# Cross-attention over four separately normalised context groups, output projection and residual

A Trainium2 kernel in raw Bass, and a series of changes to it. Each change is traced through the code, then its result is given.

`project_context` multiplies the context by per-group K and V weights, using high and low float32r parts in three passes, and stores the results in `kT` and the `v_*_rows` tensors. Sync loads raw pieces, scalar and vector split them, PE multiplies, and sync stores from the double-buffered `k_out` and `v_out`. `attend` then runs 80 units (16 batches by 5 channel blocks) as a software pipeline of slots with eight steps each. A unit passes through `queries`, `scores` with maxima and sums, `transpose_lse`, transposed scores with `values`, and `output` with `add_output`, spread over six slots. Rings of three hold the packed operands, the single bank `m_ps` is shared by queries, transposes and outputs, and counting semaphores order all engines and DMA queues.

## The inputs

The reference program's inputs, by name, type and shape:

~~~text
x: float32 [16, 512, 640]
ctx_2048: float32 [16, 512, 1024]
L0_xattn_to_q_w: float32 [640, 640]
L0_xattn_to_k_w: float32 [1024, 640]
L0_xattn_to_v_w: float32 [1024, 640]
L0_xattn_to_k_object_w: float32 [1024, 640]
L0_xattn_to_v_object_w: float32 [1024, 640]
L0_xattn_to_k_others_w: float32 [1024, 640]
L0_xattn_to_v_others_w: float32 [1024, 640]
L0_xattn_to_k_ip_w: float32 [1024, 640]
L0_xattn_to_v_ip_w: float32 [1024, 640]
L0_xattn_to_out_w: float32 [640, 640]
L0_xattn_to_out_b: float32 [640]
~~~

## The kernel

This version passes the check below.

~~~python
from contextlib import ExitStack
import concourse.bass as bass
from concourse import mybir
ALU = mybir.AluOpType
ACT = mybir.ActivationFunctionType
AX_X = mybir.AxisListType.X
F32 = mybir.dt.float32
F32R = mybir.dt.float32r
BF16 = mybir.dt.bfloat16
BATCH = 16
TOK = 512
CH = 640
CTX = 1024
HD = 32
P = 128
QC = CH // P
CC = CTX // P
HPU = P // HD
N_TXT, N_OBJ, N_OTH = 77, 4, 4
SMALL = N_TXT + N_OBJ + N_OTH
N_IP = TOK - SMALL
REST = P - SMALL
GROUPS = 4
SCALE = float(HD) ** -0.5
HI, LO = 0, 1
PASSES = ((HI, HI), (HI, LO), (LO, HI))
IPN = TOK - SMALL + 1
TXT_B = 4
REST_B = 8
N_TXT_RUNS = BATCH // TXT_B
N_REST_RUNS = BATCH // REST_B
RUN_OBJ = N_TXT_RUNS
RUN_OTH = RUN_OBJ + 1
RUN_REST = RUN_OTH + 1
RUN_IP = RUN_REST + N_REST_RUNS
RUNS = RUN_IP + BATCH
RAW = 4
WS = 3
def v_tiles(n):
    return [(a, min(P, n - a)) for a in range(0, n, P)]
def wait(eng, sem, value):
    if isinstance(value, int) and value <= 0:
        return
    eng.wait_ge(sem, value)
def project_context(nc, d):
    with ExitStack() as ctx:
        def sb(name, shape, dt):
            return ctx.enter_context(nc.sbuf_tensor(name, shape, dt))
        def sem(name):
            return ctx.enter_context(nc.semaphore(name))
        w = sb("w_split", [P, WS, 2, CC, CH], F32R)
        c = sb("ctx_split", [P, 2, 2, CC, IPN], F32R)
        raw = sb("raw", [P, RAW, CH], F32)
        k_out = sb("k_out", [P, 2, 2, TOK], F32R)
        v_out = sb("v_out", [P, 2, CH], F32)
        k_ps = ctx.enter_context(nc.psum_tensor("k_ps", [P, 2, 512], F32))
        v_ps = ctx.enter_context(nc.psum_tensor("v_ps", [P, 2, 2, 512], F32))
        raw_in = [sem(f"raw_in{r}") for r in range(RAW)]
        piece_hi = sem("piece_hi")
        piece_lo = sem("piece_lo")
        k_acc = sem("k_acc")
        k_hi = sem("k_hi")
        k_lo = sem("k_lo")
        v_acc = sem("v_acc")
        v_sb = sem("v_sb")
        k_stored = [sem(f"k_stored{r}") for r in range(2)]
        v_stored = [sem(f"v_stored{r}") for r in range(2)]
        W_ORDER = [("k_txt", 0, -1), ("v_txt", 1, -1), ("k_obj", 2, 0), ("v_obj", 0, RUN_OBJ - 1),
                   ("k_oth", 1, RUN_OBJ - 1), ("v_oth", 2, RUN_OBJ), ("k_ip", 0, RUN_OBJ), ("v_ip", 1, RUN_OTH)]
        SLOT = {name: slot for name, slot, _ in W_ORDER}
        def group_of(run):
            return ("txt" if run < RUN_OBJ else "obj" if run < RUN_OTH else "oth" if run < RUN_REST else
                    "rest" if run < RUN_IP else "ip")
        def width(run):
            return {"txt": TXT_B * N_TXT, "obj": BATCH * N_OBJ, "oth": BATCH * N_OTH, "rest": REST_B * REST,
                    "ip": IPN}[group_of(run)]
        def k_blocks(run):
            return 0 if group_of(run) == "rest" else QC
        def tiles(run):
            if group_of(run) == "ip":
                return [(P * (t + 1) - SMALL + 1, P) for t in range(TOK // P - 1)]
            return v_tiles(width(run))
        k_base, v_base, lots = [0], [0], []
        for run in range(RUNS):
            k_base.append(k_base[-1] + k_blocks(run))
            v_base.append(v_base[-1] + len(tiles(run)))
        lots += [("w", "k_txt"), ("c", 0), ("w", "v_txt")]
        for run in range(RUNS - 1):
            lots += [("c", run + 1)] + [("w", name) for name, _, after in W_ORDER if after == run]
        LOT = {lot: n for n, lot in enumerate(lots)}
        def pieces_upto(kind, which):
            return CC * (LOT[(kind, which)] + 1)
        def ready(run):
            need = [pieces_upto("c", run)]
            g = "ip" if group_of(run) == "rest" else group_of(run)
            need += [pieces_upto("w", f"v_{g}")] + [pieces_upto("w", f"k_{g}")] * (k_blocks(run) > 0)
            return max(need)
        PER_TURN = 2
        TURNS = (BATCH - PER_TURN) // PER_TURN
        D_PIECE, D_K, D_V = PER_TURN * CC, PER_TURN * QC, PER_TURN * len(tiles(RUN_IP))
        def ctx_src(run0, i, n):
            g, rows = group_of(run0), slice(n * P, (n + 1) * P)
            if g == "ip":
                return d["ctxT"][run0 - RUN_IP + PER_TURN * i, rows, TOK - IPN:TOK]
            if g == "txt":
                return d["ctxT_txt"][rows, run0 * width(0):(run0 + 1) * width(0)]
            if g == "rest":
                return d["ctxT_rest"][rows, (run0 - RUN_REST) * width(run0):(run0 - RUN_REST + 1) * width(run0)]
            return d[f"ctxT_{g}"][rows, :]
        def in_turns(eng, one_run):
            for run in range(RUN_IP):
                one_run(run, 0)
            with eng.Fori(0, TURNS) as i:
                for run in range(RUN_IP, RUN_IP + PER_TURN):
                    one_run(run, i)
            for run in range(RUNS - PER_TURN, RUNS):
                one_run(run, 0)
        block = ctx.enter_context(nc.Block())
        @block.sync
        def _(sp):
            def load(k0, i, src):
                wait(sp, piece_lo, k0 - RAW + 1 + D_PIECE * i)
                sp.dma_start(raw[:, k0 % RAW, 0:src.shape[-1]], src).then_inc(raw_in[k0 % RAW], 16)
            def load_w(name):
                for n in range(CC):
                    load(CC * LOT[("w", name)] + n, 0, d[name][n * P:(n + 1) * P, :])
            load_w("k_txt")
            for n in range(CC):
                load(CC * LOT[("c", 0)] + n, 0, ctx_src(0, 0, n))
            load_w("v_txt")
            def store_k(run0, i, m):
                k0, g, n = k_base[run0] + m, group_of(run0), width(run0)
                wait(sp, k_lo, k0 + 1 + D_K * i)
                for part in (HI, LO):
                    rows = slice(m * P, (m + 1) * P)
                    if g == "ip":
                        dst = d["kT"][run0 - RUN_IP + PER_TURN * i, part, rows, SMALL:TOK]
                        src = k_out[:, k0 % 2, part, 1:n]
                    else:
                        at, size = {"txt": (0, N_TXT), "obj": (N_TXT, N_OBJ), "oth": (N_TXT + N_OBJ, N_OTH)}[g]
                        b0 = TXT_B * run0 if g == "txt" else 0
                        dst = d["kT"][b0:b0 + n // size, part, rows, at:at + size].rearrange("b p t -> p b t")
                        src = k_out[:, k0 % 2, part, 0:n].rearrange("p (b t) -> p b t", t=size)
                    sp.dma_start(dst, src.bitcast(F32)).then_inc(k_stored[k0 % 2], 16)
            def store_v(run0, i, t):
                v0, g, (a, rows) = v_base[run0] + t, group_of(run0), tiles(run0)[t]
                if g == "ip":
                    dst = d["v_ip_rows"][run0 - RUN_IP + PER_TURN * i, t * P:(t + 1) * P, :]
                else:
                    a += {"txt": run0, "rest": run0 - RUN_REST}.get(g, 0) * width(run0)
                    dst = d[f"v_{g}_rows"][a:a + rows, :]
                wait(sp, v_sb, v0 + 1 + D_V * i)
                sp.dma_start(dst, v_out[0:rows, v0 % 2, :]).then_inc(v_stored[v0 % 2], 16)
            def one_run(run0, i):
                steps = [(store_k, m) for m in range(k_blocks(run0))] + [(store_v, t) for t in range(len(tiles(run0)))]
                for n in range(CC):
                    if run0 < RUNS - 1:
                        load(CC * LOT[("c", run0 + 1)] + n, i, ctx_src(run0 + 1, i, n))
                    if n < len(steps):
                        steps[n][0](run0, i, steps[n][1])
                for name, _, after in W_ORDER:
                    if after == run0:
                        load_w(name)
            in_turns(sp, one_run)
            for r in range(2):
                sp.wait_ge(k_stored[r], 32 * ((k_base[RUNS] - r + 1) // 2))
                sp.wait_ge(v_stored[r], 16 * ((v_base[RUNS] - r + 1) // 2))
        @block.scalar
        def _(act):
            def split_hi(k0, i, dst, n):
                wait(act, raw_in[k0 % RAW], 16 * (k0 // RAW + 1) + 16 * (D_PIECE // RAW) * i)
                nc.scalar.activation(dst, raw[:, k0 % RAW, 0:n], ACT.Copy).then_inc(piece_hi, 1)
            def split_ctx(run0, i, n):
                if n == 0:
                    wait(act, v_acc, v_base[max(run0 - 1, 0)] + D_V * i)
                split_hi(CC * LOT[("c", run0)] + n, i, c[:, run0 % 2, HI, n, 0:width(run0)], width(run0))
            def split_w(name, after):
                wait(act, v_acc, v_base[after + 1])
                for n in range(CC):
                    split_hi(CC * LOT[("w", name)] + n, 0, w[:, SLOT[name], HI, n, :], CH)
            split_w("k_txt", -1)
            for n in range(CC):
                split_ctx(0, 0, n)
            split_w("v_txt", -1)
            def keep_k(run0, i, m):
                k0, n = k_base[run0] + m, width(run0)
                wait(act, k_acc, k0 + 1 + D_K * i)
                wait(act, k_stored[k0 % 2], 32 * (k0 // 2) + 16 * D_K * i)
                nc.scalar.activation(k_out[:, k0 % 2, HI, 0:n], k_ps[:, k0 % 2, 0:n], ACT.Copy).then_inc(k_hi, 1)
            def keep_v(run0, i, t):
                v0, rows = v_base[run0] + t, tiles(run0)[t][1]
                wait(act, v_acc, v0 + 1 + D_V * i)
                wait(act, v_stored[v0 % 2], 16 * (v0 // 2) + 8 * D_V * i)
                nc.scalar.activation(v_out[0:rows, v0 % 2, :].rearrange("p (a n) -> p a n", a=2),
                                     v_ps[0:rows, v0 % 2, :, 0:CH // 2], ACT.Copy).then_inc(v_sb, 1)
            def one_run(run0, i):
                steps = [(keep_k, m) for m in range(k_blocks(run0))] + [(keep_v, t) for t in range(len(tiles(run0)))]
                for n in range(CC):
                    if run0 < RUNS - 1:
                        split_ctx(run0 + 1, i, n)
                    if n < len(steps):
                        steps[n][0](run0, i, steps[n][1])
                for name, _, after in W_ORDER:
                    if after == run0:
                        split_w(name, after)
            in_turns(act, one_run)
        @block.vector
        def _(dve):
            def split_lo(k0, i, hi, lo, n):
                wait(dve, piece_hi, k0 + 1 + D_PIECE * i)
                nc.vector.tensor_tensor(lo, raw[:, k0 % RAW, 0:n], hi.bitcast(F32), ALU.subtract).then_inc(piece_lo, 1)
            def split_ctx(run0, i, n):
                b, wd = run0 % 2, width(run0)
                split_lo(CC * LOT[("c", run0)] + n, i, c[:, b, HI, n, 0:wd], c[:, b, LO, n, 0:wd], wd)
            def split_w(name):
                s = SLOT[name]
                for n in range(CC):
                    split_lo(CC * LOT[("w", name)] + n, 0, w[:, s, HI, n, :], w[:, s, LO, n, :], CH)
            split_w("k_txt")
            for n in range(CC):
                split_ctx(0, 0, n)
            split_w("v_txt")
            def keep_k(run0, i, m):
                k0, n = k_base[run0] + m, width(run0)
                wait(dve, k_hi, k0 + 1 + D_K * i)
                nc.vector.tensor_tensor(k_out[:, k0 % 2, LO, 0:n], k_ps[:, k0 % 2, 0:n],
                                        k_out[:, k0 % 2, HI, 0:n].bitcast(F32), ALU.subtract).then_inc(k_lo, 1)
            def one_run(run0, i):
                for n in range(CC):
                    if run0 < RUNS - 1:
                        split_ctx(run0 + 1, i, n)
                    if n < k_blocks(run0):
                        keep_k(run0, i, n)
                for name, _, after in W_ORDER:
                    if after == run0:
                        split_w(name)
            in_turns(dve, one_run)
        @block.tensor
        def _(pe):
            def one_run(run0, i):
                g, n, b = group_of(run0), width(run0), run0 % 2
                wg = "ip" if g == "rest" else g
                wait(pe, piece_lo, ready(run0) + D_PIECE * i)
                for m in range(k_blocks(run0)):
                    k0, s = k_base[run0] + m, SLOT[f"k_{wg}"]
                    wait(pe, k_lo, k0 - 1 + D_K * i)
                    for q in range(CC):
                        for z, (pw, px) in enumerate(PASSES):
                            last = nc.tensor.matmul(k_ps[:, k0 % 2, 0:n], w[:, s, pw, q, m * P:(m + 1) * P],
                                                    c[:, b, px, q, 0:n], start=(q == 0 and z == 0),
                                                    stop=(q == CC - 1 and z == len(PASSES) - 1))
                    last.then_inc(k_acc, 1)
                s = SLOT[f"v_{wg}"]
                for t, (a, rows) in enumerate(tiles(run0)):
                    v0 = v_base[run0] + t
                    wait(pe, v_sb, v0 - 1 + D_V * i)
                    for half in range(2):
                        for q in range(CC):
                            for z, (px, pw) in enumerate(PASSES):
                                last = nc.tensor.matmul(
                                    v_ps[0:rows, v0 % 2, half, 0:CH // 2], c[:, b, px, q, a:a + rows],
                                    w[:, s, pw, q, half * (CH // 2):(half + 1) * (CH // 2)],
                                    start=(q == 0 and z == 0), stop=(q == CC - 1 and z == len(PASSES) - 1))
                    last.then_inc(v_acc, 1)
            in_turns(pe, one_run)
UNITS = BATCH * QC
RING = 3
LOOP = RING * QC
STEPS = 8
QT = TOK // P
KT = TOK // P
PAIRS = HPU * QT // 2
ITEMS = HPU * KT
PR = 8
XR = 3
ROWS_S = 3 * HD
ROWS_ST = ROWS_S + 2 * GROUPS
BLOCKS = ((HI, HI), (LO, HI), (HI, LO))
IP = GROUPS - 1
LAST_LAG = 5
def attend(nc, d):
    with ExitStack() as ctx:
        def sb(name, shape, dt):
            return ctx.enter_context(nc.sbuf_tensor(name, shape, dt))
        def psum(name, shape):
            return ctx.enter_context(nc.psum_tensor(name, shape, F32))
        def sem(name):
            return ctx.enter_context(nc.semaphore(name))
        wq = sb("wq", [P, 2, QC, CH], F32R)
        wo = sb("wo", [P, 2, QC, CH], F32R)
        xraw = sb("xraw", [P, XR, CH], F32)
        xs = sb("xs", [P, 2, QC, TOK], F32R)
        q_out = sb("q_out", [P, 2, TOK], F32R)
        qpack = sb("qpack", [P, RING, HPU, TOK], F32R)
        kpack = sb("kpack", [P, RING, HPU, TOK], F32R)
        group_rows = sb("group_rows", [P, TOK], F32)
        vt = sb("vt", [P, RING, KT, P], F32)
        small = sb("small", [P, HPU * QT, SMALL], F32)
        negmax = sb("negmax", [P, RING, QT, GROUPS, HPU], F32)
        sums = sb("sums", [P, RING, QT, GROUPS, HPU], F32)
        logs = sb("logs", [P, QT, GROUPS, HPU], F32)
        neglse = sb("neglse", [P, QT, GROUPS, HPU], F32)
        neglse2 = sb("neglse2", [P, QT, 2, GROUPS, HPU], F32R)
        lse_rows = sb("lse_rows", [2 * GROUPS * HPU, TOK], F32R)
        unused = sb("unused", [P, 2, 2, N_IP], BF16)
        probs = sb("probs", [P, PR, TOK], F32)
        heads = sb("heads", [P, RING, 2, TOK], F32R)
        acc = sb("acc", [P, QC, TOK], F32)
        ident = sb("ident", [P, P], F32)
        bias = sb("bias", [P, QC], F32)
        s_ps = psum("s_ps", [P, 2, 2, 512])
        st_ps = psum("st_ps", [P, 2, 512])
        o_ps = psum("o_ps", [P, 512])
        m_ps = psum("m_ps", [P, 512])
        const_in = sem("const_in")
        raw_in = [sem(f"raw2_in{r}") for r in range(XR)]
        x_hi, x_lo = sem("x_hi"), sem("x_lo")
        rows_set = sem("rows_set")
        q_acc, q_hi, q_lo = sem("q_acc"), sem("q_hi"), sem("q_lo")
        q_packed = [sem(f"q_packed{r}") for r in range(RING)]
        k_packed = [sem(f"k_packed{r}") for r in range(RING)]
        v_in = [sem(f"v_in{r}") for r in range(RING)]
        s_done = sem("s_done")
        s_max = sem("s_max")
        s_exp = sem("s_exp")
        row_max = sem("row_max")
        sm_sub = sem("sm_sub")
        sm_exp = sem("sm_exp")
        sm_sum = sem("sm_sum")
        ln_done = sem("ln_done")
        lse_step = sem("lse_step")
        lse_t = sem("lse_t")
        lse_sb = sem("lse_sb")
        lse_packed = [sem(f"lse_packed{r}") for r in range(RING)]
        st_done = sem("st_done")
        p_done = sem("p_done")
        pv_done = sem("pv_done")
        o_hi, o_lo = sem("o_hi"), sem("o_lo")
        y_done = sem("y_done")
        y_added = sem("y_added")
        res_in = [sem(f"res_in{c}") for c in range(QC)]
        y_out = [sem(f"y_out{c}") for c in range(QC)]
        def count(per, k, i, more=0):
            return per * k + more + per * LOOP * i
        def use(k, i):
            return k // RING + 1 + (LOOP // RING) * i
        def batch(k, i):
            return k // QC + (LOOP // QC) * i
        def there(k, i):
            return 0 <= k < UNITS if isinstance(i, int) else True
        PRELUDE = LAST_LAG
        TURNS = (UNITS - PRELUDE) // LOOP
        assert PRELUDE + TURNS * LOOP == UNITS
        def in_slots(eng, slot):
            for m in range(PRELUDE):
                slot(m, 0)
            with eng.Fori(0, TURNS) as i:
                for m in range(PRELUDE, PRELUDE + LOOP):
                    slot(m, i)
            for m in range(UNITS, UNITS + LAST_LAG):
                slot(m, 0)
        def pair_at(m, k):
            return (m - 1, k - 6) if k >= 6 else (m - 2, k + 2)
        def items_at(m, k):
            u, at = (m - 3, k - 3) if k >= 3 else (m - 4, k + 5)
            return u, (2 * at, 2 * at + 1)
        PIECES_W = 2 * QC
        def piece(k, i, c):
            return PIECES_W + k + c
        block = ctx.enter_context(nc.Block())
        @block.sync
        def _(sp):
            sp.dma_start(ident[:, :], d["ident"]).then_inc(const_in, 16)
            sp.dma_start(bias[:, :], d["bias"]).then_inc(const_in, 16)
            sp.dma_start(group_rows[ROWS_S:ROWS_ST, :], d["group_rows"]).then_inc(const_in, 16)
            def load(n, i, src):
                wait(sp, x_lo, n - XR + 1 + LOOP * i)
                sp.dma_start(xraw[:, n % XR, 0:src.shape[-1]], src).then_inc(raw_in[n % XR], 16)
            for c in range(QC):
                sp.dma_start(acc[:, c, :], d["xT"][0, c * P:(c + 1) * P, :]).then_inc(res_in[c], 16)
            for z, name in enumerate(("wq", "wo")):
                for c in range(QC):
                    load(z * QC + c, 0, d[name][c * P:(c + 1) * P, :])
            def pack(u, i):
                r, b, cols = u % RING, batch(u, i), slice(u % QC * P, (u % QC + 1) * P)
                wait(sp, st_done, count(ITEMS, u - RING + 1, i))
                for n, (_, part) in enumerate(BLOCKS):
                    sp.dma_start(kpack[n * HD:(n + 1) * HD, r, :, :].bitcast(F32),
                                 d["kT"][b, part, cols, :].rearrange("(j c) t -> c j t", c=HD)).then_inc(k_packed[r], 16)
                wait(sp, q_lo, count(1, u, i, 1))
                for n, (part, _) in enumerate(BLOCKS):
                    for j in range(HPU):
                        sp.dma_start(qpack[n * HD:(n + 1) * HD, r, j, :].bitcast(F32),
                                     q_out[j * HD:(j + 1) * HD, part, :].bitcast(F32)).then_inc(q_packed[r], 16)
                wait(sp, pv_done, count(KT, u - RING + 1, i))
                row = 0
                for g, n in (("txt", N_TXT), ("obj", N_OBJ), ("oth", N_OTH), ("rest", REST)):
                    sp.dma_start(vt[row:row + n, r, 0, :], d[f"v_{g}_rows"][bass.ds(b * n, n), cols]).then_inc(v_in[r], 16)
                    row += n
                sp.dma_start(vt[:, r, 1:KT, :], d["v_ip_rows"][b, :, cols].rearrange("(t p) n -> p t n", p=P))\
                    .then_inc(v_in[r], 16)
            def slot(m, i):
                if m % QC == 0 and there(m, i):
                    for c in range(QC):
                        load(piece(m, i, c), i, d["xT"][batch(m, i), c * P:(c + 1) * P, :])
                u = m - 3
                if there(u, i):
                    wait(sp, lse_sb, count(1, u, i, 1))
                    sp.dma_start(qpack[ROWS_S:ROWS_ST, u % RING, :, :].bitcast(F32), lse_rows[:, :].bitcast(F32)).then_inc(lse_packed[u % RING], 16)
                if there(m - 1, i):
                    pack(m - 1, i)
                u = m - 5
                if there(u, i) and u % QC == QC - 1:
                    b = batch(u, i)
                    for c in range(QC):
                        wait(sp, y_added, count(QC, u, i, c + 1))
                        sp.dma_start(d["yT"][b, c * P:(c + 1) * P, :], acc[:, c, :]).then_inc(y_out[c], 16)
                    if m < UNITS + LAST_LAG - 1:
                        for c in range(QC):
                            wait(sp, y_out[c], 16 * (b + 1))
                            sp.dma_start(acc[:, c, :], d["xT"][b + 1, c * P:(c + 1) * P, :]).then_inc(res_in[c], 16)
            in_slots(sp, slot)
            for c in range(QC):
                sp.wait_ge(y_out[c], 16 * BATCH)
        @block.gpsimd
        def _(pool):
            pool.wait_ge(const_in, 48)
            for r in range(RING):
                for j in range(HPU):
                    nc.gpsimd.tensor_copy(kpack[ROWS_S:ROWS_ST, r, j, :], group_rows[ROWS_S:ROWS_ST, :]).then_inc(rows_set, 1)
        @block.tensor
        def _(pe):
            pe.wait_ge(const_in, 48)
            pe.wait_ge(rows_set, RING * HPU)
            def scores(u, p, i):
                j, t0, n = p // 2, 2 * (p % 2), PAIRS * u + p
                if p == 0:
                    wait(pe, q_packed[u % RING], 16 * len(BLOCKS) * HPU * use(u, i))
                    wait(pe, k_packed[u % RING], 16 * len(BLOCKS) * use(u, i))
                wait(pe, s_exp, count(PAIRS, u, i, p - 1))
                for z in range(2):
                    t = t0 + z
                    last = nc.tensor.matmul(s_ps[:, n % 2, z, :], qpack[0:ROWS_S, u % RING, j, t * P:(t + 1) * P],
                                            kpack[0:ROWS_S, u % RING, j, :], start=True, stop=True)
                last.then_inc(s_done, 1)
            def scores_t(u, items, i):
                r = u % RING
                if items[0] == 0:
                    wait(pe, lse_packed[r], 16 * use(u, i))
                for x in items:
                    kt, j = x // HPU, x % HPU
                    wait(pe, p_done, count(ITEMS, u, i, x - 1))
                    nc.tensor.matmul(st_ps[:, x % 2, :], kpack[0:ROWS_ST, r, j, kt * P:(kt + 1) * P],
                                     qpack[0:ROWS_ST, r, j, :], start=True, stop=True).then_inc(st_done, 1)
            def values(u, kt, i):
                r = u % RING
                if kt == 0:
                    wait(pe, v_in[r], 16 * 5 * use(u, i))
                    wait(pe, o_lo, count(1, u, i))
                wait(pe, p_done, count(ITEMS, u, i, HPU * (kt + 1)))
                for j in range(HPU):
                    last = nc.tensor.matmul(o_ps[j * HD:(j + 1) * HD, :], vt[:, r, kt, j * HD:(j + 1) * HD],
                                            probs[:, (HPU * kt + j) % PR, :], start=(kt == 0), stop=(kt == KT - 1))
                last.then_inc(pv_done, 1)
            def queries(u, i, products):
                if products[0] == 0:
                    wait(pe, y_added, count(QC, u - 4, i))
                    wait(pe, x_lo, piece(u // QC * QC, i, QC) + LOOP * i)
                cols = slice(u % QC * P, (u % QC + 1) * P)
                for n in products:
                    c, (pw, px) = n // len(PASSES), PASSES[n % len(PASSES)]
                    last = nc.tensor.matmul(m_ps[:, :], wq[:, pw, c, cols], xs[:, px, c, :], start=(n == 0),
                                            stop=(n == QC * len(PASSES) - 1))
                if products[-1] == QC * len(PASSES) - 1:
                    last.then_inc(q_acc, 1)
            def transpose_lse(u, i):
                wait(pe, q_lo, count(1, u, i, 3) if there(u + 2, i) else UNITS)
                wait(pe, lse_step, count(3, u, i, 3))
                for t in range(QT):
                    last = nc.tensor.transpose(m_ps[0:2 * GROUPS * HPU, t * P:(t + 1) * P],
                                               neglse2[:, t, :, :, :].bitcast(F32).rearrange("p a g j -> p (a g j)"),
                                               ident[:, :])
                last.then_inc(lse_t, 1)
            def output(u, i, c):
                if c == 0:
                    wait(pe, o_lo, count(1, u, i, 1))
                    wait(pe, lse_sb, count(1, u, i, 3) if there(u + 2, i) else UNITS)
                wait(pe, y_added, count(QC, u, i, c))
                for n, (pw, po) in enumerate(PASSES):
                    last = nc.tensor.matmul(m_ps[:, :], wo[:, pw, u % QC, c * P:(c + 1) * P], heads[:, u % RING, po, :],
                                            start=(n == 0), stop=(n == len(PASSES) - 1))
                last.then_inc(y_done, 1)
            def slot(m, i):
                for k in range(STEPS):
                    if k in (2, 3, 4) and there(m - 5, i):
                        output(m - 5, i, 2 * (k - 2))
                    u, p = pair_at(m, k)
                    if there(u, i):
                        scores(u, p, i)
                    u, items = items_at(m, k)
                    if there(u, i):
                        scores_t(u, items, i)
                    if k == 6 and there(m, i):
                        queries(m, i, range(0, 8))
                    if k == 7 and there(m, i):
                        queries(m, i, range(8, QC * len(PASSES)))
                    if k == 1 and there(m - 3, i):
                        transpose_lse(m - 3, i)
                    if k in (2, 3) and there(m - 5, i):
                        output(m - 5, i, 2 * (k - 2) + 1)
                    for at, lag, kt in ((5, 3, 0), (7, 3, 1), (1, 4, 2), (3, 4, 3)):
                        if k == at and there(m - lag, i):
                            values(m - lag, kt, i)
            in_slots(pe, slot)
        @block.scalar
        def _(act):
            def split_hi(n, i, dst, width):
                wait(act, raw_in[n % XR], 16 * (n // XR + 1) + 16 * (LOOP // XR) * i)
                nc.scalar.activation(dst, xraw[:, n % XR, 0:width], ACT.Copy).then_inc(x_hi, 1)
            for z, w in enumerate((wq, wo)):
                for c in range(QC):
                    split_hi(z * QC + c, 0, w[:, HI, c, :], CH)
            def prob(u, items, i):
                for x in items:
                    wait(act, st_done, count(ITEMS, u, i, x + 1))
                    if x % HPU == 0:
                        wait(act, pv_done, count(KT, u, i, x // HPU - 1))
                    nc.scalar.activation(probs[:, x % PR, :], st_ps[:, x % 2, :], ACT.Exp).then_inc(p_done, 1)
            def ip_sums(u, p, i):
                j, t0, n, r = p // 2, 2 * (p % 2), PAIRS * u + p, u % RING
                wait(act, s_max, count(2 * PAIRS, u, i, 2 * (p + 1)))
                for z in range(2):
                    t = t0 + z
                    last = nc.scalar.activation(unused[:, n % 2, z, :], s_ps[:, n % 2, z, SMALL:TOK], ACT.Exp,
                                                bias=negmax[:, r, t, IP, j:j + 1],
                                                accum_out=sums[:, r, t, IP, j:j + 1])
                last.then_inc(s_exp, 1)
            def small_exp(u, h, i):
                wait(act, sm_sub, count(4, u, i, 2 * (h + 1)))
                half = small[:, h * 8:(h + 1) * 8, :]
                nc.scalar.activation(half, half, ACT.Exp).then_inc(sm_exp, 1)
            def logs_of(u, i):
                wait(act, sm_sum, count(4, u, i, 4))
                wait(act, s_exp, count(PAIRS, u, i, PAIRS))
                wait(act, lse_step, count(3, u, i))
                nc.scalar.activation(logs[:, :, :, :], sums[:, u % RING, :, :, :], ACT.Ln).then_inc(ln_done, 1)
            def slot(m, i):
                for k in range(STEPS):
                    if k == 0 and there(m - 3, i):
                        logs_of(m - 3, i)
                    if k == 0 and there(m - 1, i):
                        u = m - 1
                        wait(act, q_acc, count(1, u, i, 1))
                        if not isinstance(i, int) or u > 0:
                            wait(act, q_packed[(u - 1) % RING], 16 * len(BLOCKS) * HPU * use(u - 1, i))
                        nc.scalar.activation(q_out[:, HI, :], m_ps[:, :], ACT.Copy, scale=SCALE).then_inc(q_hi, 1)
                    u, items = items_at(m, k)
                    if there(u, i):
                        prob(u, items, i)
                    u, p = pair_at(m, k)
                    if there(u, i):
                        ip_sums(u, p, i)
                    if k in (3, 7) and there(m - 2, i):
                        small_exp(m - 2, k // 4, i)
                    if k == 4 and there(m - 4, i):
                        u = m - 4
                        wait(act, pv_done, count(KT, u, i, KT))
                        wait(act, y_done, count(QC, u - 1, i, 1))
                        nc.scalar.activation(heads[:, u % RING, HI, :], o_ps[:, :], ACT.Copy).then_inc(o_hi, 1)
                    if m % QC == 0 and k < QC and there(m, i):
                        if k == 0:
                            wait(act, q_acc, count(1, m, i))
                        split_hi(piece(m, i, k), i, xs[:, HI, k, :], TOK)
            in_slots(act, slot)
        @block.vector
        def _(dve):
            def split_lo(n, i, hi, lo, width):
                wait(dve, x_hi, n + 1 + LOOP * i)
                nc.vector.tensor_tensor(lo, xraw[:, n % XR, 0:width], hi.bitcast(F32), ALU.subtract).then_inc(x_lo, 1)
            for z, w in enumerate((wq, wo)):
                for c in range(QC):
                    split_lo(z * QC + c, 0, w[:, HI, c, :], w[:, LO, c, :], CH)
            def pair_max(u, p, i):
                j, t0, n, r = p // 2, 2 * (p % 2), PAIRS * u + p, u % RING
                wait(dve, s_done, count(PAIRS, u, i, p + 1))
                nc.vector.tensor_reduce(negmax[:, r, t0:t0 + 2, IP, j], s_ps[:, n % 2, :, SMALL:TOK], AX_X, ALU.max,
                                        negate=True).then_inc(s_max, 1)
                if p % (PAIRS // 2) == 0:
                    wait(dve, sm_sum, count(4, u - 1, i, 2 + 2 * (p // (PAIRS // 2))))
                w = j * QT + t0
                nc.vector.tensor_copy(small[:, w:w + 2, :], s_ps[:, n % 2, :, 0:SMALL]).then_inc(s_max, 1)
            def halves(h):
                s = small[:, h * 8:(h + 1) * 8, :]
                return (s[:, :, 0:N_TXT].rearrange("p (j t) n -> p j t n", t=QT),
                        s[:, :, N_TXT:SMALL].rearrange("p (j t) (g n) -> p j t g n", t=QT, g=2))
            def stat(tile, r, h):
                s = tile[:, r, :, :, 2 * h:2 * h + 2]
                return (s[:, :, 0, :].rearrange("p t j -> p j t"), s[:, :, 1:3, :].rearrange("p t g j -> p j t g"))
            def less_max(u, h, i):
                (txt, two), (m_txt, m_two) = halves(h), stat(negmax, u % RING, h)
                wait(dve, s_max, count(2 * PAIRS, u, i, PAIRS * (h + 1)))
                nc.vector.tensor_reduce(m_txt, txt, AX_X, ALU.max, negate=True).then_inc(row_max, 1)
                for j in range(2):
                    last = nc.vector.tensor_reduce(m_two[:, j], two[:, j], AX_X, ALU.max, negate=True)
                last.then_inc(row_max, 1)
                wait(dve, row_max, count(4, u, i, 2 * (h + 1)))
                nc.vector.tensor_tensor(txt, txt, m_txt.unsqueeze(3).to_broadcast([P, 2, QT, N_TXT]), ALU.add)\
                    .then_inc(sm_sub, 1)
                for j in range(2):
                    last = nc.vector.tensor_tensor(two[:, j], two[:, j],
                                                   m_two[:, j].unsqueeze(3).to_broadcast([P, QT, 2, N_OBJ]), ALU.add)
                last.then_inc(sm_sub, 1)
            def small_sums(u, h, i):
                (txt, two), (s_txt, s_two) = halves(h), stat(sums, u % RING, h)
                wait(dve, sm_exp, count(2, u, i, h + 1))
                nc.vector.tensor_reduce(s_txt, txt, AX_X, ALU.add).then_inc(sm_sum, 1)
                for j in range(2):
                    last = nc.vector.tensor_reduce(s_two[:, j], two[:, j], AX_X, ALU.add)
                last.then_inc(sm_sum, 1)
            def lse_parts(u, i):
                wait(dve, lse_t, count(1, u, i))
                wait(dve, ln_done, count(1, u, i, 1))
                nc.vector.tensor_tensor(neglse[:, :, :, :], negmax[:, u % RING, :, :, :], logs[:, :, :, :],
                                        ALU.subtract).then_inc(lse_step, 1)
                wait(dve, lse_step, count(3, u, i, 1))
                nc.vector.tensor_copy(neglse2[:, :, HI, :, :], neglse[:, :, :, :]).then_inc(lse_step, 1)
                wait(dve, lse_step, count(3, u, i, 2))
                nc.vector.tensor_tensor(neglse2[:, :, LO, :, :], neglse[:, :, :, :],
                                        neglse2[:, :, HI, :, :].bitcast(F32), ALU.subtract).then_inc(lse_step, 1)
            def lse_keep(u, i):
                wait(dve, lse_t, count(1, u, i, 1))
                if not isinstance(i, int) or u > 0:
                    wait(dve, lse_packed[(u - 1) % RING], 16 * use(u - 1, i))
                nc.vector.tensor_copy(lse_rows[:, :], m_ps[0:2 * GROUPS * HPU, :]).then_inc(lse_sb, 1)
            def add_output(u, i, c):
                wait(dve, y_done, count(QC, u, i, c + 1))
                if u % QC == 0:
                    wait(dve, res_in[c], 16 * (batch(u, i) + 1))
                    dve.wait_ge(const_in, 48)
                    nc.vector.scalar_tensor_tensor(out=acc[:, c, :], in0=m_ps[:, :], scalar=bias[:, c:c + 1],
                                                   in1=acc[:, c, :], op0=ALU.add, op1=ALU.add).then_inc(y_added, 1)
                else:
                    wait(dve, y_added, count(QC, u - 1, i, c + 1))
                    nc.vector.tensor_tensor(acc[:, c, :], m_ps[:, :], acc[:, c, :], ALU.add).then_inc(y_added, 1)
            def slot(m, i):
                for k in range(STEPS):
                    if k == 0 and there(m - 1, i):
                        wait(dve, q_hi, count(1, m - 1, i, 1))
                        nc.vector.scalar_tensor_tensor(out=q_out[:, LO, :], in0=m_ps[:, :], scalar=SCALE,
                                                       in1=q_out[:, HI, :].bitcast(F32), op0=ALU.mult,
                                                       op1=ALU.subtract).then_inc(q_lo, 1)
                    if k == 0 and there(m - 3, i):
                        lse_parts(m - 3, i)
                    if k in (3, 4) and there(m - 5, i):
                        add_output(m - 5, i, 2 * k - 5)
                    u, p = pair_at(m, k)
                    if there(u, i):
                        pair_max(u, p, i)
                    if k == 1 and there(m - 3, i):
                        lse_keep(m - 3, i)
                    if k in (2, 3, 4) and there(m - 5, i):
                        add_output(m - 5, i, 2 * (k - 2))
                    if k in (2, 6) and there(m - 2, i):
                        less_max(m - 2, k // 4, i)
                    if k in (4, 7) and there(m - 2, i):
                        small_sums(m - 2, k // 6, i)
                    if k == 4 and there(m - 4, i):
                        u = m - 4
                        wait(dve, o_hi, count(1, u, i, 1))
                        nc.vector.tensor_tensor(heads[:, u % RING, LO, :], o_ps[:, :],
                                                heads[:, u % RING, HI, :].bitcast(F32), ALU.subtract).then_inc(o_lo, 1)
                    if m % QC == 0 and k < QC and there(m, i):
                        split_lo(piece(m, i, k), i, xs[:, HI, k, :], xs[:, LO, k, :], TOK)
            in_slots(dve, slot)
WEIGHTS = {"k_txt": "to_k_w", "v_txt": "to_v_w", "k_obj": "to_k_object_w", "v_obj": "to_v_object_w",
           "k_oth": "to_k_others_w", "v_oth": "to_v_others_w", "k_ip": "to_k_ip_w", "v_ip": "to_v_ip_w",
           "wq": "to_q_w", "wo": "to_out_w"}
def build(nc, d):
    project_context(nc, d)
    attend(nc, d)
def kernel(**inputs):
    import numpy as _np
    import concourse.bacc as _bacc
    from concourse import mybir as _mybir
    from concourse.bass_utils import run_bass_kernel_spmd as _run
    x, context = _np.asarray(inputs["x"]), _np.asarray(inputs["ctx_2048"])
    host = {"xT": x.transpose(0, 2, 1), "ctxT": context.transpose(0, 2, 1)}
    by_channel = context.transpose(2, 0, 1)
    at = 0
    for g, n in (("txt", N_TXT), ("obj", N_OBJ), ("oth", N_OTH), ("rest", REST)):
        host[f"ctxT_{g}"] = by_channel[:, :, at:at + n].reshape(CTX, BATCH * n)
        at += n
    for name, source in WEIGHTS.items():
        host[name] = _np.asarray(inputs[f"L0_xattn_{source}"])
    host["bias"] = _np.asarray(inputs["L0_xattn_to_out_b"]).reshape(QC, P).T
    bounds = [0, N_TXT, N_TXT + N_OBJ, SMALL, TOK]
    rows = _np.zeros((2 * GROUPS, TOK), _np.float32)
    for g in range(GROUPS):
        rows[[g, GROUPS + g], bounds[g]:bounds[g + 1]] = 1
    host["group_rows"] = rows
    host["ident"] = _np.eye(P, dtype=_np.float32)
    nc = _bacc.Bacc("TRN2", target_bir_lowering=False, num_devices=1)
    arrays, d = {}, {}
    for name, a in host.items():
        arrays[f"in_{name}"] = _np.ascontiguousarray(a)
        d[name] = nc.dram_tensor(f"in_{name}", a.shape, F32, kind="ExternalInput").ap()
    d["kT"] = nc.dram_tensor("kT", (BATCH, 2, CH, TOK), F32, kind="Internal").ap()
    for g, n in (("txt", N_TXT), ("obj", N_OBJ), ("oth", N_OTH), ("rest", REST)):
        d[f"v_{g}_rows"] = nc.dram_tensor(f"v_{g}_rows", (BATCH * n, CH), F32, kind="Internal").ap()
    d["v_ip_rows"] = nc.dram_tensor("v_ip_rows", (BATCH, TOK - P, CH), F32, kind="Internal").ap()
    d["yT"] = nc.dram_tensor("out_yT", (BATCH, CH, TOK), F32, kind="ExternalOutput").ap()
    build(nc, d)
    r = _run(nc, [arrays], core_ids=[0])
    return _np.ascontiguousarray(r.results[0]["out_yT"].transpose(0, 2, 1))
~~~

## The check

Each version is built for the chip and then run in the instruction-level simulator with its race detector on. The run must end, and the outputs must be finite and agree with the reference within bounds. A version can fail by a data race (a PSUM bank conflict among them), a semaphore race, a deadlock, NaN or inf, wrong values, a read of memory that it has not written, or a refusal by the build. The simulator fills memory that was never written with NaN and refuses most reads of bytes that still belong to an earlier tile.

## Change 1, to the kernel above

~~~diff
--- before.py
+++ after.py
@@ -152,12 +152,14 @@
                 wait(sp, v_sb, v0 + 1 + D_V * i)
                 sp.dma_start(dst, v_out[0:rows, v0 % 2, :]).then_inc(v_stored[v0 % 2], 16)
             def one_run(run0, i):
-                steps = [(store_k, m) for m in range(k_blocks(run0))] + [(store_v, t) for t in range(len(tiles(run0)))]
+                blocks = k_blocks(run0)
                 for n in range(CC):
                     if run0 < RUNS - 1:
                         load(CC * LOT[("c", run0 + 1)] + n, i, ctx_src(run0 + 1, i, n))
-                    if n < len(steps):
-                        steps[n][0](run0, i, steps[n][1])
+                    if n < blocks:
+                        store_k(run0, i, n)
+                    elif n - blocks < len(tiles(run0)):
+                        store_v(run0, i, n - blocks)
                 for name, _, after in W_ORDER:
                     if after == run0:
                         load_w(name)
@@ -194,12 +196,14 @@
                 nc.scalar.activation(v_out[0:rows, v0 % 2, :].rearrange("p (a n) -> p a n", a=2),
                                      v_ps[0:rows, v0 % 2, :, 0:CH // 2], ACT.Copy).then_inc(v_sb, 1)
             def one_run(run0, i):
-                steps = [(keep_k, m) for m in range(k_blocks(run0))] + [(keep_v, t) for t in range(len(tiles(run0)))]
+                blocks = k_blocks(run0)
                 for n in range(CC):
                     if run0 < RUNS - 1:
                         split_ctx(run0 + 1, i, n)
-                    if n < len(steps):
-                        steps[n][0](run0, i, steps[n][1])
+                    if n < blocks:
+                        keep_k(run0, i, n)
+                    elif n - blocks < len(tiles(run0)):
+                        keep_v(run0, i, n - blocks)
                 for name, _, after in W_ORDER:
                     if after == run0:
                         split_w(name, after)
@@ -277,6 +281,7 @@
 ROWS_ST = ROWS_S + 2 * GROUPS
 BLOCKS = ((HI, HI), (LO, HI), (HI, LO))
 IP = GROUPS - 1
+Y_STEPS = range(2, 2 + QC)
 LAST_LAG = 5
 def attend(nc, d):
     with ExitStack() as ctx:
@@ -500,14 +505,16 @@
                     u, items = items_at(m, k)
                     if there(u, i):
                         scores_t(u, items, i)
-                    if k == 6 and there(m, i):
-                        queries(m, i, range(0, 8))
-                    if k == 7 and there(m, i):
-                        queries(m, i, range(8, QC * len(PASSES)))
+                    if k == 0 and there(m - 1, i):
+                        queries(m - 1, i, range(10, QC * len(PASSES)))
                     if k == 1 and there(m - 3, i):
                         transpose_lse(m - 3, i)
-                    if k in (2, 3) and there(m - 5, i):
-                        output(m - 5, i, 2 * (k - 2) + 1)
+                    if k in Y_STEPS and there(m - 5, i):
+                        output(m - 5, i, k - Y_STEPS[0])
+                    if k == 6 and there(m, i):
+                        queries(m, i, range(0, 4))
+                    if k == 7 and there(m, i):
+                        queries(m, i, range(4, 10))
                     for at, lag, kt in ((5, 3, 0), (7, 3, 1), (1, 4, 2), (3, 4, 3)):
                         if k == at and there(m - lag, i):
                             values(m - lag, kt, i)
@@ -517,6 +524,7 @@
             def split_hi(n, i, dst, width):
                 wait(act, raw_in[n % XR], 16 * (n // XR + 1) + 16 * (LOOP // XR) * i)
                 nc.scalar.activation(dst, xraw[:, n % XR, 0:width], ACT.Copy).then_inc(x_hi, 1)
+            nc.scalar.preload_act_table_set("natural_log_exp_and_others")
             for z, w in enumerate((wq, wo)):
                 for c in range(QC):
                     split_hi(z * QC + c, 0, w[:, HI, c, :], CH)
@@ -548,15 +556,15 @@
                 for k in range(STEPS):
                     if k == 0 and there(m - 3, i):
                         logs_of(m - 3, i)
+                    u, items = items_at(m, k)
+                    if there(u, i):
+                        prob(u, items, i)
                     if k == 0 and there(m - 1, i):
                         u = m - 1
                         wait(act, q_acc, count(1, u, i, 1))
                         if not isinstance(i, int) or u > 0:
                             wait(act, q_packed[(u - 1) % RING], 16 * len(BLOCKS) * HPU * use(u - 1, i))
                         nc.scalar.activation(q_out[:, HI, :], m_ps[:, :], ACT.Copy, scale=SCALE).then_inc(q_hi, 1)
-                    u, items = items_at(m, k)
-                    if there(u, i):
-                        prob(u, items, i)
                     u, p = pair_at(m, k)
                     if there(u, i):
                         ip_sums(u, p, i)
@@ -644,22 +652,20 @@
                     nc.vector.tensor_tensor(acc[:, c, :], m_ps[:, :], acc[:, c, :], ALU.add).then_inc(y_added, 1)
             def slot(m, i):
                 for k in range(STEPS):
+                    u, p = pair_at(m, k)
+                    if there(u, i):
+                        pair_max(u, p, i)
+                    if k == 0 and there(m - 3, i):
+                        lse_parts(m - 3, i)
                     if k == 0 and there(m - 1, i):
                         wait(dve, q_hi, count(1, m - 1, i, 1))
                         nc.vector.scalar_tensor_tensor(out=q_out[:, LO, :], in0=m_ps[:, :], scalar=SCALE,
                                                        in1=q_out[:, HI, :].bitcast(F32), op0=ALU.mult,
                                                        op1=ALU.subtract).then_inc(q_lo, 1)
-                    if k == 0 and there(m - 3, i):
-                        lse_parts(m - 3, i)
-                    if k in (3, 4) and there(m - 5, i):
-                        add_output(m - 5, i, 2 * k - 5)
-                    u, p = pair_at(m, k)
-                    if there(u, i):
-                        pair_max(u, p, i)
                     if k == 1 and there(m - 3, i):
                         lse_keep(m - 3, i)
-                    if k in (2, 3, 4) and there(m - 5, i):
-                        add_output(m - 5, i, 2 * (k - 2))
+                    if k in Y_STEPS and there(m - 5, i):
+                        add_output(m - 5, i, k - Y_STEPS[0])
                     if k in (2, 6) and there(m - 2, i):
                         less_max(m - 2, k // 4, i)
                     if k in (4, 7) and there(m - 2, i):
~~~

The change spreads the fifteen products of `queries` over steps 6, 7 and the next slot's step 0, adds one `output` per step of `Y_STEPS`, reorders scalar and vector work, and preloads an activation table set. Two things are to be checked: whether `m_ps` belongs to `queries` alone from product 0 until `q_lo`, and whether the new orders on the engines leave no circular wait.

`queries` of unit m puts products 0–3 at step 6 and 4–9 at step 7 of slot m, and 10–14 at step 0 of slot m + 1. Product 0 waits for `y_added` of 5(m − 4), and the next writer, `transpose_lse` at step 1, waits for `q_lo` of unit m; for m < 2 it is the next `queries`, behind a `scores` that waits for `q_packed`. That span of `m_ps` belongs to `queries`. At step 0 PE issues its scores before the last products, ACT runs `prob` before it waits for `q_acc`, and `pair_max` needs only those scores, so no circle closes at that step.

The break lies between `output` and `add_output`. The block `if k in (2, 3, 4) and there(m - 5, i):` still stands at the top of PE's step loop, and `if k in Y_STEPS and there(m - 5, i):` joins it. At step 2 both call `output` with c = 0; for unit 0 the `y_added` count is 0 in both.

The first call raises `y_done` to 1, which is all that `add_output` awaits from PE before reading `m_ps`. The second call's three matmuls write the same bank, unordered against that read. The repeated product also supplies the `y_done` of 2 meant for c = 1.

Verdict: it fails with a data race.

Result: the version failed with a data race.

~~~text
PsumBankConflict: PSUM bank conflict (core 0): DVE READ(m_ps) and the earlier PE WRITE(m_ps) both use PSUM bank 7, partitions 0-31, and nothing orders them: the earlier instruction is PE instruction #6115 and engine DVE is only synchronized with PE instructions through #6110. Two engines may not access one 2048-byte PSUM bank within the same 32-partition quadrant at the same time, reads included and whether or not their bytes overlap (here partitions 0-127 on PE and 0-127 on DVE): the bank is one single-ported RAM per partition and the hardware does not arbitrate. On trn2 the NEFF runs to completion and NRT reports TRAINIUM_NC_ERROR_TYPE_PSUM_COLLISION (NRT_EXEC_COMPLETED_WITH_ERR, code 1004), a colliding read can return corrupted data and a colliding Activation or DVE write is mostly dropped; measured for every pairing of a PE write, an Activation read or write and a DVE read or write in one block, clean across quadrants and across banks. Order the two with a semaphore wait, or put them on different banks. (neuron-cc's scheduler fences such pairs, in a pass concourse does not run; Tile serializes the accesses to each PSUM bank.)
[cut]
~~~

## Change 2, to the kernel above

~~~diff
--- before.py
+++ after.py
@@ -162,9 +162,6 @@
                     if after == run0:
                         load_w(name)
             in_turns(sp, one_run)
-            for r in range(2):
-                sp.wait_ge(k_stored[r], 32 * ((k_base[RUNS] - r + 1) // 2))
-                sp.wait_ge(v_stored[r], 16 * ((v_base[RUNS] - r + 1) // 2))
         @block.scalar
         def _(act):
             def split_hi(k0, i, dst, n):
~~~

The change removes the waits on `k_stored` and `v_stored` that close the sync engine's program in `project_context`. Two things are to be checked: whether every store to `kT` and the `v_*_rows` tensors has landed before `pack` in `attend` reads them, and whether the last reads of `k_out` and `v_out` are over before `attend` reuses their memory.

The last run has K blocks 105–109 and V tiles 65–67, and `one_run` issues its five `store_k` before its first `store_v`. `keep_v` of tile 67 waits for `v_stored[1]` of 16 · 33 = 528, every odd tile through 65. Tile 65 is a 128-row store on all 16 DMA engines. The Trainium skill's page "DMA: Bandwidth & Descriptors" states that a semaphore increment lands only after every earlier write of that engine, so all `kT` stores have landed before sync passes `v_sb` of 68. Tiles 66 and 67 are covered in `attend`: load 3 waits for `x_lo` of 1, which follows `raw_in[0]` from a later 128-row load on the same rings. `pack` comes behind such loads and reads finished rows.

The reads of `k_out` ended with those landed stores. `w`, `c`, `raw` and `k_out` take 122,880 + 54,784 + 10,240 + 8,192 = 196,096 bytes per partition, and `v_out` is allocated after them. All tensors of `attend` sum to 193,708 bytes, so its loads stay below `v_out` and the last two reads are undisturbed.

Verdict: it passes the check.

Result: the version passed the check.

## Change 3, to the kernel above

This one passes the check and is taken as given; a later change starts from it.

~~~diff
--- before.py
+++ after.py
@@ -121,6 +121,9 @@
             def load(k0, i, src):
                 wait(sp, piece_lo, k0 - RAW + 1 + D_PIECE * i)
                 sp.dma_start(raw[:, k0 % RAW, 0:src.shape[-1]], src).then_inc(raw_in[k0 % RAW], 16)
+            def load_ctx(run0, i):
+                for n in range(CC):
+                    load(CC * LOT[("c", run0)] + n, i, ctx_src(run0, i, n))
             def load_w(name):
                 for n in range(CC):
                     load(CC * LOT[("w", name)] + n, 0, d[name][n * P:(n + 1) * P, :])
~~~

## Change 4, to the kernel above

~~~diff
--- before.py
+++ after.py
@@ -302,7 +302,7 @@
         neglse = sb("neglse", [P, QT, GROUPS, HPU], F32)
         neglse2 = sb("neglse2", [P, QT, 2, GROUPS, HPU], F32R)
         lse_rows = sb("lse_rows", [2 * GROUPS * HPU, TOK], F32R)
-        unused = sb("unused", [P, 2, 2, N_IP], BF16)
+        unused = sb("unused", [P, 2, N_IP], BF16)
         probs = sb("probs", [P, PR, TOK], F32)
         heads = sb("heads", [P, RING, 2, TOK], F32R)
         acc = sb("acc", [P, QC, TOK], F32)
@@ -406,6 +406,7 @@
                 u = m - 3
                 if there(u, i):
                     wait(sp, lse_sb, count(1, u, i, 1))
+                    wait(sp, st_done, count(ITEMS, u - 1, i, 1))
                     sp.dma_start(qpack[ROWS_S:ROWS_ST, u % RING, :, :].bitcast(F32), lse_rows[:, :].bitcast(F32)).then_inc(lse_packed[u % RING], 16)
                 if there(m - 1, i):
                     pack(m - 1, i)
@@ -531,7 +532,7 @@
                 wait(act, s_max, count(2 * PAIRS, u, i, 2 * (p + 1)))
                 for z in range(2):
                     t = t0 + z
-                    last = nc.scalar.activation(unused[:, n % 2, z, :], s_ps[:, n % 2, z, SMALL:TOK], ACT.Exp,
+                    last = nc.scalar.activation(unused[:, z, :], s_ps[:, n % 2, z, SMALL:TOK], ACT.Exp,
                                                 bias=negmax[:, r, t, IP, j:j + 1],
                                                 accum_out=sums[:, r, t, IP, j:j + 1])
                 last.then_inc(s_exp, 1)
@@ -585,8 +586,6 @@
                 wait(dve, s_done, count(PAIRS, u, i, p + 1))
                 nc.vector.tensor_reduce(negmax[:, r, t0:t0 + 2, IP, j], s_ps[:, n % 2, :, SMALL:TOK], AX_X, ALU.max,
                                         negate=True).then_inc(s_max, 1)
-                if p % (PAIRS // 2) == 0:
-                    wait(dve, sm_sum, count(4, u - 1, i, 2 + 2 * (p // (PAIRS // 2))))
                 w = j * QT + t0
                 nc.vector.tensor_copy(small[:, w:w + 2, :], s_ps[:, n % 2, :, 0:SMALL]).then_inc(s_max, 1)
             def halves(h):
~~~

The change drops one dimension of `unused`, adds a wait on `st_done` before the copy of `lse_rows`, and removes the `sm_sum` wait from `pair_max`. Two things are to be checked: whether successive `ip_sums` writes to the same part of `unused` are ordered, and whether `pair_max` overwrites `small` only after `small_exp` and `small_sums` of the previous unit are done with it.

`ip_sums` now writes `unused[:, z, :]`, so pairs 0 and 1 share bytes that `n % 2` kept apart. In unit 0, pair 1 waits for `s_max` of 4; the `pair_max` behind it waits for `s_done` of 2; the `scores` behind that waits for `s_exp` of p − 1 = 0. Pair 0's `s_exp` first gates p = 2. No link orders pair 1's z = 0 write after pair 0's, which is a write-after-write race. Only the simulator's rule is broken: nothing reads `unused`, each `accum_out` has its own column, and the Trainium skill's page "TensorE: Matmul & The Clock Gate" calls ACT strict FIFO.

`pair_max` of unit u starts on half 0 of `small` at step 6 of slot u + 1, and on half 1 at step 2 of slot u + 2. `small_sums` of unit u − 1, which waits for `sm_exp`, reads those halves at steps 4 and 7 of slot u + 1, earlier in DVE's strict FIFO queue. Without the `sm_sum` wait the copies still come behind those reads in that queue, but in unit 1 no wait orders the first copy into half 0 after them. The race on `unused` already stands in unit 0, which has no previous unit.

Verdict: it fails with a data race.

Result: the version failed with a data race.

~~~text
RaceCondition: Single-core race (core 0)
WRITE(unused) without proper synchronization with prior op WRITE(unused) which is Activation instruction #451, but this WRITE is only synchronized with Activation instructions through #450.
Prior Instruction I-9795 : ACT Activation wait:S[s_max]>=2 out=[dt.bfloat16@unused_set:[[854, 128], [1, 427]], dt.float32@sums_set+12:[[192, 128], [1, 1]]] in=[dt.float32@s_ps_set+85:[[2048, 128], [1, 427]], dt.float32@negmax_set+12:[[192, 128], [1, 1]], 1, 0] func=ActivationFunctionType.Exp 
Current Instruction I-9798 : ACT Activation wait:S[s_max]>=4 out=[dt.bfloat16@unused_set:[[854, 128], [1, 427]], dt.float32@sums_set+44:[[192, 128], [1, 1]]] in=[dt.float32@s_ps_set+1109:[[2048, 128], [1, 427]], dt.float32@negmax_set+44:[[192, 128], [1, 1]], 1, 0] func=ActivationFunctionType.Exp 
~~~

## Change 5, on top of change 3

~~~diff
--- before.py
+++ after.py
@@ -384,7 +384,13 @@
             for z, name in enumerate(("wq", "wo")):
                 for c in range(QC):
                     load(z * QC + c, 0, d[name][c * P:(c + 1) * P, :])
-            def pack(u, i):
+            def slot(m, i):
+                if m % QC == 0 and there(m, i):
+                    for c in range(QC):
+                        load(piece(m, i, c), i, d["xT"][batch(m, i), c * P:(c + 1) * P, :])
+                u = m - 1
+                if not there(u, i):
+                    return
                 r, b, cols = u % RING, batch(u, i), slice(u % QC * P, (u % QC + 1) * P)
                 wait(sp, st_done, count(ITEMS, u - RING + 1, i))
                 for n, (_, part) in enumerate(BLOCKS):
@@ -402,35 +408,34 @@
                     row += n
                 sp.dma_start(vt[:, r, 1:KT, :], d["v_ip_rows"][b, :, cols].rearrange("(t p) n -> p t n", p=P))\
                     .then_inc(v_in[r], 16)
+            in_slots(sp, slot)
+        @block.gpsimd
+        def _(pool):
+            for c in range(QC):
+                pool.dma_start(acc[:, c, :], d["xT"][0, c * P:(c + 1) * P, :]).then_inc(res_in[c], 16)
+            pool.wait_ge(const_in, 48)
+            for r in range(RING):
+                for j in range(HPU):
+                    nc.gpsimd.tensor_copy(kpack[ROWS_S:ROWS_ST, r, j, :], group_rows[ROWS_S:ROWS_ST, :]).then_inc(rows_set, 1)
             def slot(m, i):
-                if m % QC == 0 and there(m, i):
-                    for c in range(QC):
-                        load(piece(m, i, c), i, d["xT"][batch(m, i), c * P:(c + 1) * P, :])
                 u = m - 3
                 if there(u, i):
-                    wait(sp, lse_sb, count(1, u, i, 1))
-                    sp.dma_start(qpack[ROWS_S:ROWS_ST, u % RING, :, :].bitcast(F32), lse_rows[:, :].bitcast(F32)).then_inc(lse_packed[u % RING], 16)
-                if there(m - 1, i):
-                    pack(m - 1, i)
+                    wait(pool, lse_sb, count(1, u, i, 1))
+                    wait(pool, st_done, count(ITEMS, u - 1, i, 1))
+                    pool.dma_start(qpack[ROWS_S:ROWS_ST, u % RING, :, :].bitcast(F32), lse_rows[:, :].bitcast(F32)).then_inc(lse_packed[u % RING], 16)
                 u = m - 5
                 if there(u, i) and u % QC == QC - 1:
                     b = batch(u, i)
                     for c in range(QC):
-                        wait(sp, y_added, count(QC, u, i, c + 1))
-                        sp.dma_start(d["yT"][b, c * P:(c + 1) * P, :], acc[:, c, :]).then_inc(y_out[c], 16)
+                        wait(pool, y_added, count(QC, u, i, c + 1))
+                        pool.dma_start(d["yT"][b, c * P:(c + 1) * P, :], acc[:, c, :]).then_inc(y_out[c], 16)
                     if m < UNITS + LAST_LAG - 1:
                         for c in range(QC):
-                            wait(sp, y_out[c], 16 * (b + 1))
-                            sp.dma_start(acc[:, c, :], d["xT"][b + 1, c * P:(c + 1) * P, :]).then_inc(res_in[c], 16)
-            in_slots(sp, slot)
+                            wait(pool, y_out[c], 16 * (b + 1))
+                            pool.dma_start(acc[:, c, :], d["xT"][b + 1, c * P:(c + 1) * P, :]).then_inc(res_in[c], 16)
+            in_slots(pool, slot)
             for c in range(QC):
-                sp.wait_ge(y_out[c], 16 * BATCH)
-        @block.gpsimd
-        def _(pool):
-            pool.wait_ge(const_in, 48)
-            for r in range(RING):
-                for j in range(HPU):
-                    nc.gpsimd.tensor_copy(kpack[ROWS_S:ROWS_ST, r, j, :], group_rows[ROWS_S:ROWS_ST, :]).then_inc(rows_set, 1)
+                pool.wait_ge(y_out[c], 16 * BATCH)
         @block.tensor
         def _(pe):
             pe.wait_ge(const_in, 48)
~~~

The change moves the `lse_rows` copy, the `yT` stores and the `acc` reloads to the gpsimd queue, which also issues loads of `acc` at its start. Two things are to be checked: whether the `res_in` value awaited in `add_output` means that batch's `acc` load has landed, and whether the copy into `qpack` follows the last `scores_t` read of that ring slot.

In the version it starts from, sync loads batch 0 into `acc` ahead of the weights, with `.then_inc(res_in[c], 16)`. The diff leaves that loop in place and opens the gpsimd program with the same five loads. Each `res_in[c]` therefore reaches 32 for batch 0, while `add_output` waits for `16 * (batch(u, i) + 1)`. Neither queue waits before these loads, so `acc[:, 0, :]` gets two writes from different queues with no semaphore wait between them. That race stands at the start of `attend`.

A chip can be harmed as well. Later, batch 1's 32 is already reached before its reload is issued, a second fault that is met only after five units.

The copy into `qpack` for unit u waits for `st_done` of 16(u − 1) + 1. Its ring slot was last read by `scores_t` of unit u − 3, which is complete at 16(u − 2), and matmuls finish in program order. That place holds; the doubled loads of `acc` break the version.

Verdict: it fails with a data race.

Result: the version failed with a data race.

~~~text
RaceCondition: Single-core race (core 0)
WRITE(acc) without proper synchronization with prior op WRITE(acc) that updates res_in0 to 16, but this WRITE only waited on res_in0 >= 0. Both are SDMA packets (numbered per (queue, engine) ring, over the whole run, in the order their producers registered them): prior is packets on SWDGE queue 0 (qPoolDynamic) engines 0,1,2,3,4,5,6,7,8,9,10,11,12,13,14,15 (#0 on engine 0); current is packets on HWDGE queue of SP (qSPDynamicHW) engines 0,1,2,3,4,5,6,7,8,9,10,11,12,13,14,15 (#547 on engine 0): different DMA queues, and nothing but a waited semaphore orders packets across queues. Remedy: wait th [cut]
[cut]
~~~

## Change 6, to the kernel above

~~~diff
--- before.py
+++ after.py
@@ -152,12 +152,14 @@
                 wait(sp, v_sb, v0 + 1 + D_V * i)
                 sp.dma_start(dst, v_out[0:rows, v0 % 2, :]).then_inc(v_stored[v0 % 2], 16)
             def one_run(run0, i):
-                steps = [(store_k, m) for m in range(k_blocks(run0))] + [(store_v, t) for t in range(len(tiles(run0)))]
+                blocks = k_blocks(run0)
                 for n in range(CC):
                     if run0 < RUNS - 1:
                         load(CC * LOT[("c", run0 + 1)] + n, i, ctx_src(run0 + 1, i, n))
-                    if n < len(steps):
-                        steps[n][0](run0, i, steps[n][1])
+                    if n < blocks:
+                        store_k(run0, i, n)
+                    elif n - blocks < len(tiles(run0)):
+                        store_v(run0, i, n - blocks)
                 for name, _, after in W_ORDER:
                     if after == run0:
                         load_w(name)
@@ -277,6 +279,7 @@
 ROWS_ST = ROWS_S + 2 * GROUPS
 BLOCKS = ((HI, HI), (LO, HI), (HI, LO))
 IP = GROUPS - 1
+Y_STEPS = range(2, 2 + QC)
 LAST_LAG = 5
 def attend(nc, d):
     with ExitStack() as ctx:
@@ -485,29 +488,30 @@
                 if c == 0:
                     wait(pe, o_lo, count(1, u, i, 1))
                     wait(pe, lse_sb, count(1, u, i, 3) if there(u + 2, i) else UNITS)
-                wait(pe, y_added, count(QC, u, i, c))
+                if c > 0 or not there(u + 2, i):
+                    wait(pe, y_added, count(QC, u, i, c))
                 for n, (pw, po) in enumerate(PASSES):
                     last = nc.tensor.matmul(m_ps[:, :], wo[:, pw, u % QC, c * P:(c + 1) * P], heads[:, u % RING, po, :],
                                             start=(n == 0), stop=(n == len(PASSES) - 1))
                 last.then_inc(y_done, 1)
             def slot(m, i):
                 for k in range(STEPS):
-                    if k in (2, 3, 4) and there(m - 5, i):
-                        output(m - 5, i, 2 * (k - 2))
                     u, p = pair_at(m, k)
                     if there(u, i):
                         scores(u, p, i)
                     u, items = items_at(m, k)
                     if there(u, i):
                         scores_t(u, items, i)
-                    if k == 6 and there(m, i):
-                        queries(m, i, range(0, 8))
-                    if k == 7 and there(m, i):
-                        queries(m, i, range(8, QC * len(PASSES)))
+                    if k == 0 and there(m - 1, i):
+                        queries(m - 1, i, range(10, QC * len(PASSES)))
                     if k == 1 and there(m - 3, i):
                         transpose_lse(m - 3, i)
-                    if k in (2, 3) and there(m - 5, i):
-                        output(m - 5, i, 2 * (k - 2) + 1)
+                    if k in Y_STEPS and there(m - 5, i):
+                        output(m - 5, i, k - Y_STEPS[0])
+                    if k == 6 and there(m, i):
+                        queries(m, i, range(0, 4))
+                    if k == 7 and there(m, i):
+                        queries(m, i, range(4, 10))
                     for at, lag, kt in ((5, 3, 0), (7, 3, 1), (1, 4, 2), (3, 4, 3)):
                         if k == at and there(m - lag, i):
                             values(m - lag, kt, i)
@@ -517,6 +521,7 @@
             def split_hi(n, i, dst, width):
                 wait(act, raw_in[n % XR], 16 * (n // XR + 1) + 16 * (LOOP // XR) * i)
                 nc.scalar.activation(dst, xraw[:, n % XR, 0:width], ACT.Copy).then_inc(x_hi, 1)
+            nc.scalar.preload_act_table_set("natural_log_exp_and_others")
             for z, w in enumerate((wq, wo)):
                 for c in range(QC):
                     split_hi(z * QC + c, 0, w[:, HI, c, :], CH)
@@ -548,15 +553,15 @@
                 for k in range(STEPS):
                     if k == 0 and there(m - 3, i):
                         logs_of(m - 3, i)
+                    u, items = items_at(m, k)
+                    if there(u, i):
+                        prob(u, items, i)
                     if k == 0 and there(m - 1, i):
                         u = m - 1
                         wait(act, q_acc, count(1, u, i, 1))
                         if not isinstance(i, int) or u > 0:
                             wait(act, q_packed[(u - 1) % RING], 16 * len(BLOCKS) * HPU * use(u - 1, i))
                         nc.scalar.activation(q_out[:, HI, :], m_ps[:, :], ACT.Copy, scale=SCALE).then_inc(q_hi, 1)
-                    u, items = items_at(m, k)
-                    if there(u, i):
-                        prob(u, items, i)
                     u, p = pair_at(m, k)
                     if there(u, i):
                         ip_sums(u, p, i)
@@ -644,22 +649,20 @@
                     nc.vector.tensor_tensor(acc[:, c, :], m_ps[:, :], acc[:, c, :], ALU.add).then_inc(y_added, 1)
             def slot(m, i):
                 for k in range(STEPS):
+                    u, p = pair_at(m, k)
+                    if there(u, i):
+                        pair_max(u, p, i)
+                    if k == 0 and there(m - 3, i):
+                        lse_parts(m - 3, i)
                     if k == 0 and there(m - 1, i):
                         wait(dve, q_hi, count(1, m - 1, i, 1))
                         nc.vector.scalar_tensor_tensor(out=q_out[:, LO, :], in0=m_ps[:, :], scalar=SCALE,
                                                        in1=q_out[:, HI, :].bitcast(F32), op0=ALU.mult,
                                                        op1=ALU.subtract).then_inc(q_lo, 1)
-                    if k == 0 and there(m - 3, i):
-                        lse_parts(m - 3, i)
-                    if k in (3, 4) and there(m - 5, i):
-                        add_output(m - 5, i, 2 * k - 5)
-                    u, p = pair_at(m, k)
-                    if there(u, i):
-                        pair_max(u, p, i)
                     if k == 1 and there(m - 3, i):
                         lse_keep(m - 3, i)
-                    if k in (2, 3, 4) and there(m - 5, i):
-                        add_output(m - 5, i, 2 * (k - 2))
+                    if k in Y_STEPS and there(m - 5, i):
+                        add_output(m - 5, i, k - Y_STEPS[0])
                     if k in (2, 6) and there(m - 2, i):
                         less_max(m - 2, k // 4, i)
                     if k in (4, 7) and there(m - 2, i):
~~~

The change spreads `queries` over two slots, issues one `output` per step, reorders scalar and vector work, preloads a table set, and makes the `y_added` wait in `output` conditional. Two things are to be checked: whether every earlier `add_output` has read `m_ps` before `output` with `c == 0` writes it, and whether `m_ps` stays with `queries` from product 0 until `q_lo`.

For c = 0 and a unit with `there(u + 2, i)`, `output` skips `y_added` of 5u but waits for `lse_sb` of u + 3. `lse_keep` of unit u + 2 raises it at step 1 of slot u + 5. The last earlier add, unit u − 1 with c = 4, stands at step 6 of slot u + 4, ahead in VectorE's strict FIFO queue. Up to unit 75, PE has also awaited 5u itself, at product 0 of `queries` for unit u + 4. Units 78 and 79 keep the wait, and c > 0 waits for 5u + c. Every earlier read is over.

`queries` of unit m issues products 0–3 and 4–9 at steps 6 and 7 of slot m, and 10–14 at step 0 of slot m + 1, with `start` only at product 0. That product waits for `y_added` of 5(m − 4), which covers the `output` just ahead of it. Until `q_acc`, PE issues otherwise only `scores`, `scores_t` and `values`, all on other banks. ACT reads after `q_acc`, DVE after `q_hi`, and `transpose_lse` at step 1 waits for `q_lo` of m + 1; for m < 2 the next writer is the next `queries`, behind a `scores` that waits for `q_packed`. The bank stays with `queries` throughout, and the next batch's `split_hi` into `xs` waits for `q_acc` first.

Verdict: it passes the check.

Result: the version passed the check.
